# A change to a kernel

A Trainium2 kernel in raw Bass for eight cores. Each change is traced through the code before it is run; then its result is given, and at the end why.

## The inputs

The reference program's inputs, by name, type and shape, before any split over the cores:

~~~text
L0_attn_x: float32 [8, 2048, 1024]
L0_attn_Wqa: float32 [1024, 64]
L0_attn_Wqb: float32 [64, 1024]
L0_attn_Wkva: float32 [1024, 32]
L0_attn_Wkvb: float32 [32, 512]
L0_attn_Wout: float32 [1024, 1024]
L0_attn_bout: float32 [1024]
L0_ffn_wqkv: float32 [2, 1024, 1536]
L0_ffn_q_scale: float32 [2, 64]
L0_ffn_k_scale: float32 [2, 64]
L0_ffn_wo: float32 [2, 512, 1024]
L0_ffn_ln_g: float32 [2, 1024]
L0_ffn_ln_b: float32 [2, 1024]
L0_ffn_w1: float32 [2, 1024, 5460]
L0_ffn_b1: float32 [2, 5460]
L0_ffn_w2: float32 [2, 2730, 1024]
L0_ffn_b2: float32 [2, 1024]
L1_attn_Wq: float32 [1024, 1024]
L1_attn_Wk: float32 [1024, 1024]
L1_attn_Wv: float32 [1024, 1024]
L1_attn_proj: float32 [64, 256]
L1_attn_Wo: float32 [1024, 1024]
L1_attn_bo: float32 [1024]
L1_ffn_w1: float32 [4096, 1024]
L1_ffn_conv_w: float32 [4096, 1, 3]
L1_ffn_conv_b: float32 [4096]
L1_ffn_w2: float32 [1024, 4096]
~~~

## The kernel

This version passes the check below. Parts that the changes do not touch are left out, as marked.

~~~python
import contextlib
import numpy as np
import concourse.bass as bass
import concourse.mybir as mybir
from concourse.bass_utils import run_bass_kernel_spmd
F32 = mybir.dt.float32
BF16 = mybir.dt.float16
B16R = mybir.dt.bfloat16
I8 = mybir.dt.int8
AF = mybir.ActivationFunctionType
ALU = mybir.AluOpType
AX = mybir.AxisListType
MAGIC = 12582912.0
S = 2048
E = 1024
NCH = 8
SBUF_LO = 16512
# ... lines 18 to 45 left out
    fr = inv_freq[:, None] * pos[None, :]
    cos = np.cos(fr)
    sin = np.sin(fr)
# ... lines 49 to 58 left out
    half = np.arange(0, DH, 2, dtype=np.float64)
# ... lines 60 to 64 left out
    scale = base[:, None] ** power[None, :]
    scale = np.concatenate([scale, scale], 0)
# ... lines 67 to 69 left out
    t["xposAq"] = np.tile(8.0 * cosq * scale, (2, 1)).astype(np.float32)
    t["xposBq"] = np.tile(8.0 * sgn * sinq * scale, (2, 1)).astype(np.float32)
    t["xposAk"] = np.tile(cosq / scale, (2, 1)).astype(np.float32)
    t["xposBk"] = np.tile(sgn * sinq / scale, (2, 1)).astype(np.float32)
# ... lines 74 to 125 left out
    w["l0f_qs"] = _lstack([np.tile(qs[l], 2)[:, None].astype(np.float32) for l in range(2)])
    w["l0f_ks"] = _lstack([np.tile(ks[l], 2)[:, None].astype(np.float32) for l in range(2)])
    def _sw(vec):
        return np.concatenate([vec[32:], vec[:32]])
    w["l0f_qs_sw"] = _lstack([np.tile(_sw(qs[l]), 2)[:, None].astype(np.float32)
                              for l in range(2)])
    w["l0f_ks_sw"] = _lstack([np.tile(_sw(ks[l]), 2)[:, None].astype(np.float32)
                              for l in range(2)])
# ... lines 134 to 176 left out
class Prog:
    def __init__(self):
        nc = bass.Bass("TRN2", target_bir_lowering=False)
        self.nc = nc
        self.dr = {}
        for name, shape, dt in DRAM_SPECS:
            self.dr[name] = nc.dram_tensor(name, list(shape), dt, kind="ExternalInput").ap()
# ... lines 184 to 190 left out
        self.pA = nc.alloc_psum_tensor("pA", [128, 2048], F32)
        self.pB = nc.alloc_psum_tensor("pB", [128, 2048], F32)
# ... lines 193 to 203 left out
    def sb(self, name, cols, dt, off, rows=128):
        size = cols * mybir.dt.size(dt)
        assert off % 32 == 0 and off + size <= SBUF_HI, (name, off, size)
        return self.nc.alloc_sbuf_tensor_at(name, [rows, cols], dt, offset=off)
    def memory(self):
        off = SBUF_LO
# ... lines 210 to 219 left out
        self.c_blkb = take("c_blkb", 128, BF16)
# ... lines 221 to 227 left out
        self.bias = {}
# ... lines 229 to 232 left out
        self.off_sca = off
        self.SCa = take("SCa", S, BF16)
        self.SCb = take("SCb", S, BF16)
        self.SC1 = take("SC1", S, F32)
        self.SC2 = take("SC2", S, F32)
        self.off_sc3 = off
        self.SC3 = take("SC3", S, F32)
        self.SC4 = take("SC4", S, F32)
        self.off_row = off
# ... lines 242 to 248 left out
        R = lambda k: self.base + k
        sb = self.sb
# ... lines 251 to 259 left out
        self.qlat = self.SCb
# ... lines 261 to 274 left out
        self.aRS = [sb(f"aRS{i}", 512, F32, R(114688 + 2048 * i)) for i in range(2)]
        self.aMX = [sb(f"aMX{i}", 8, BF16, R(118784 + 32 * i)) for i in range(4)]
        self.wob = sb("wob", 8 * E, BF16, self.off_sca)
# ... lines 278 to 285 stand in the diff
        self.tabA = sb("tabA", S, F32, R(147712))
        self.tabB = self.SC4
        self.fATT = [sb(f"fATT{c}", S, BF16, R(33024 + 4096 * c)) for c in range(4)]
# ... lines 289 to 292 left out
        self.fwob = sb("fwob", 4 * E, BF16, self.off_row)
# ... lines 294 to 301 left out
        self.W1F = [sb(f"W1F{i}", 1408, BF16, self.off_sca + 2816 * i if i < 14 else R(147712 + 2816 * (i - 14)))
# ... lines 303 to 306 left out
        self.fres = [sb(f"fres{i}", 512, F32, self.off_row + 2048 * i) for i in range(4)]
# ... lines 308 to 317 left out
        self.cVT = [sb(f"cVT{t}", 1536, BF16, R(98304 + 3072 * t)) for t in range(16)]
# ... lines 319 to 363 left out
    def semaphores(self):
# ... lines 365 to 387 left out
        self.at_na = s("at_na")
        self.at_out = s("at_out")
# ... lines 390 to 408 stand in the diff
        self.c_wv = s("c_wv")
        self.c_z = s("c_z")
# ... lines 411 to 417 stand in the diff
        self.la_q = s("la_q")
        self.la_ka = s("la_ka")
# ... lines 420 to 463 left out
        self.h_x = [self.f[f"ff_in{i}"] for i in range(4)]
        self.h_x0 = 256
# ... lines 466 to 472 stand in the diff
        self.h_o = s("h_o")
    def join(self, e):
# ... lines 475 to 518 left out
    def vector_program(self, v):
        v.wait_ge(self.s_const, 9 * 16)
        for dst, src in ((self.c_onesmb, self.c_onesm), (self.c_blkb, self.c_blkf), (self.c_e0b, self.c_e0),
                         (self.c_id16, self.c_ident)):
            v.tensor_copy(dst[:], src[:]).then_inc(self.s_cast, 1)
# ... lines 524 to 646 left out
        for t, src in ((self.c_ident, "ident"), (self.c_ones, "ones_col"), (self.c_onesm, "ones_mat"),
                       (self.c_blkf, "blk_mat"), (self.c_e0, "e0_mat"), (self.c_bias, "cbias"),
                       (self.bias["l0a_bout"], "l0a_bout")):
# ... lines 650 to 695 left out
        for tt in range(16):
# ... lines 697 to 719 left out
        sc = (self.SCa, self.SCb)
# ... lines 721 to 733 left out
        sc = (self.SCa, self.SCb)
# ... lines 735 to 749 left out
        sc = (self.SCa, self.SCb)
# ... lines 751 to 778 left out
        for tt in range(16):
# ... lines 780 to 788 left out
        pA, pB = self.pA, self.pB
# ... lines 790 to 811 left out
        for tt in range(16):
# ... lines 813 to 817 left out
        pA, pB = self.pA, self.pB
# ... lines 819 to 834 left out
        for tt in range(16):
# ... lines 836 to 839 left out
    def aattn_pe(self, t):
        pA, pB = self.pA, self.pB
        units, groups = self.aunits(), self.agroups()
        maxima = {u[0]: u[6] for u in units if u[7]}
        for what, k in self.aorder(units, groups):
# ... lines 845 to 866 left out
            elif what == "st":
                n, h, qt, first, last, entries = groups[k]
                s0 = 512 * (k % 2)
# ... lines 870 to 891 left out
    def aattn_act(self, s):
# ... lines 893 to 903 left out
        for k, (n, h, qt, first, last, entries) in enumerate(groups):
            since = 0 if first else since + 1
            s0 = 512 * (k % 2)
# ... lines 907 to 910 left out
            s.activation(self.aPT[k % 4][:, 0:width], self.pB[:, s0:s0 + width], AF.Exp,
                         scale=0.125).then_inc(self.at_exp, 1)
# ... lines 913 to 915 left out
    def aattn_dve(self, v):
        pA, pB = self.pA, self.pB
        units, groups = self.aunits(), self.agroups()
        for what, k in self.aorder(units, groups):
            if what == "scores":
                n, h, b, c0, c1, col, count, last = units[k]
                s0 = 1024 * (k % 2)
# ... lines 923 to 953 left out
    def aout_pe(self, t):
        self.wmean_pe(t)
        t.wait_ge(self.ao_w, 16)
        for oc in range(8):
# ... lines 958 to 962 left out
            for c in range(NCH):
                for nb in range(4):
                    i = t.matmul(pt[:, 512 * nb:512 * (nb + 1)], self.wob[:, E * c + 128 * oc:E * c + 128 * (oc + 1)],
                                 self.aATT[c][:, 512 * nb:512 * (nb + 1)], start=(c == 0), stop=(c == NCH - 1))
            i.then_inc(self.ao_pe, 1)
    def aout_dve(self, v):
        self.wmean_dve(v)
        for oc in range(8):
            pt = self.pA if oc % 2 == 0 else self.pB
            v.wait_ge(self.tin_in[oc % 4], 80 + 16 * (oc // 4))
            x = self.X[oc]
            v.wait_ge(self.ao_pe, oc + 1)
# ... lines 975 to 983 stand in the diff
                q.dma_start(self.park_int[c], self.INT[c][:, 1:1 + S]).then_inc(self.fpk, 16)
            q.wait_ge(self.fpk, 128)
    def fx0_act(self, s, l):
        f = self.f
# ... lines 988 to 1136 stand in the diff
        f, b0 = self.f, self.f_before[l]
        pA, pB = self.pA, self.pB
        wins = self.fwindows()
        def scores(n, qs4):
# ... lines 1141 to 1144 left out
            s0 = 1024 * (k % 2)
            if k >= 2:
                t.wait_ge(f["sp_dve"], b0["sp_dve"] + k - 1)
            q = self.QF[h][:, 512 * w + 128 * qs4:512 * w + 128 * qs4 + 128]
            if w > 0:
                key = 512 * (w - 1) + 128 * qs4
                t.matmul(pA[:, s0:s0 + 512], q, self.KF[h][:, key:key + 512], start=True, stop=False)
                t.matmul(pA[:, s0:s0 + 128], self.c_id16[:], self.c_dn16[:], start=False, stop=True)
                t.matmul(pA[:, s0 + 512:s0 + 640], q, self.KF[h][:, key + 512:key + 640], start=True, stop=False)
                m = t.matmul(pA[:, s0 + 512:s0 + 640], self.c_id16[:], self.c_up16[:], start=False, stop=True)
            else:
                n1 = 128 * (qs4 + 1)
                t.matmul(pA[:, s0:s0 + n1], q, self.KF[h][:, 0:n1], start=True, stop=False)
                m = t.matmul(pA[:, s0 + n1 - 128:s0 + n1], self.c_id16[:], self.c_up16[:], start=False, stop=True)
            m.then_inc(f["sp_pe"], 1)
        def row(n):
            if n >= len(wins):
                return
            t.wait_ge(f["sp_dve"], b0["sp_dve"] + 4 * n + 4)
            if n >= 1:
                t.wait_ge(f["row"], b0["row"] + n)
# ... lines 1166 to 1168 left out
            m.then_inc(f["tp"], 1)
        def scores_t(n, g, kk):
            h, w = wins[n]
            c0 = 512 * (kk % 2)
            if g == 0:
                t.wait_ge(f["row"], b0["row"] + n + 1)
            if kk >= 2:
                t.wait_ge(f["fexp"], b0["fexp"] + kk - 1)
# ... lines 1177 to 1181 left out
            m.then_inc(f["fqk"], 1)
# ... lines 1183 to 1216 left out
    def fattn_act(self, s, l):
        f, b0 = self.f, self.f_before[l]
        pB = self.pB
# ... lines 1220 to 1230 left out
        for n, (h, w) in enumerate(wins):
            for g, grp in enumerate(self.fgroups(w)):
                c0 = 512 * (kk % 2)
# ... lines 1234 to 1243 left out
        f, b0 = self.f, self.f_before[l]
        pA, pB = self.pA, self.pB
# ... lines 1246 to 1262 left out
            v.tensor_copy(self.QF[h][64:65, 512 * w:512 * (w + 1)], pB[0:1, 1536:2048]).then_inc(f["row"], 1)
# ... lines 1264 to 1279 left out
            v.tensor_copy(self.fO[n % 2][:], pB[:, 1024:1536]).then_inc(f["fev"], 1)
    def fattn_pool(self, g, l):
        f, b0 = self.f, self.f_before[l]
# ... lines 1283 to 1289 left out
    def ffn_sp(self, q, l):
        f, b0 = self.f, self.f_before[l]
        dst = self.fstash(l)[1]
# ... lines 1293 to 1307 left out
    def ffn_pe(self, t, l):
        f, b0 = self.f, self.f_before[l]
        pA, pB = self.pA, self.pB
        t.wait_ge(f["w1f"], b0["w1f"] + 256)
        for tt in range(4):
# ... lines 1313 to 1333 left out
            for oc in range(8):
                n = 8 * tt + oc
                c0 = 512 * (oc % 2)
# ... lines 1337 to 1345 left out
    def ffn_act(self, s, l):
        f, b0 = self.f, self.f_before[l]
        bg = self.bias["l0f_b1g"]
        for tt in range(4):
            for j in range(22):
# ... lines 1351 to 1353 left out
                s.wait_ge(f["ff_g"], b0["ff_g"] + n + 1)
                if n >= 2:
                    s.wait_ge(f["ff_mul"], b0["ff_mul"] + n - 1)
                s.activation(self.fgl[n % 2][0:m, :], self.pA[0:m, col:col + 512], AF.Gelu,
                             bias=bg[0:m, 22 * l + j:22 * l + j + 1]).then_inc(f["ff_gelu"], 1)
            if l == 0:
                for oc in range(8):
                    n = 8 * tt + oc
                    s.wait_ge(f["ff_v"], b0["ff_v"] + n + 1)
                    s.copy(self.X0B[oc][:, 1 + 512 * tt:513 + 512 * tt], self.fout[n % 3][:]).then_inc(f["x0b"], 1)
    def ffn_dve(self, v, l):
        f, b0 = self.f, self.f_before[l]
        ba, b2 = self.bias["l0f_b1a"], self.bias["l0f_b2"]
        for tt in range(4):
            if tt >= 1:
                v.wait_ge(f["ff_o"], b0["ff_o"] + 8 * tt)
            for j in range(22):
# ... lines 1371 to 1373 left out
                v.wait_ge(f["ff_a"], b0["ff_a"] + n + 1)
                v.wait_ge(f["ff_gelu"], b0["ff_gelu"] + n + 1)
                v.scalar_tensor_tensor(self.GT[j][0:m, :], self.pA[0:m, col:col + 512],
                                       ba[0:m, 22 * l + j:22 * l + j + 1], self.fgl[n % 2][0:m, :], ALU.add,
                                       ALU.mult).then_inc(f["ff_mul"], 1)
            for oc in range(8):
                n = 8 * tt + oc
                c0 = 512 * (oc % 2)
                v.wait_ge(f["ff_o"], b0["ff_o"] + n + 1)
                v.wait_ge(f[f"ff_in{n % 4}"], b0[f"ff_in{n % 4}"] + 16 * (n // 4 + 1))
                if n >= 3:
                    v.wait_ge(f[f"ff_st{n % 3}"], b0[f"ff_st{n % 3}"] + 16 * (n // 3))
                    if l == 0:
                        v.wait_ge(f["x0b"], 8 + n - 2)
                v.scalar_tensor_tensor(self.fout[n % 3][:], self.pB[:, c0:c0 + 512], b2[:, 8 * l + oc:8 * l + oc + 1],
                                       self.fres[n % 4][:], ALU.add, ALU.add).then_inc(f["ff_v"], 1)
    def fin_sp(self, q):
        for c in range(NCH):
            q.dma_start(self.X[c][:], self.park_main[c]).then_inc(self.fin_x, 16)
        for c in range(NCH):
            if c >= 2:
                q.wait_ge(self.fin_v, c - 1)
            q.dma_start(self.FIN[c % 2][:], self.park_int[c]).then_inc(self.fin_f[c % 2], 16)
        q.wait_ge(self.fin_x, 128)
# ... lines 1398 to 1404 stand in the diff
            pt = self.pA if oc % 2 == 0 else self.pB
            v.wait_ge(self.tin_in[oc % 4], 112 + 16 * (oc // 4))
            x = self.X[oc]
            v.wait_ge(self.ao_pe, 8 + oc + 1)
            v.scalar_tensor_tensor(x[:], pt[:], self.bias["l1a_bo"][:, oc:oc + 1], x[:], ALU.add,
                                   ALU.add).then_inc(self.ao_v, 1)
    def fgroups(self, w):
# ... lines 1412 to 1417 left out
        if w > 0:
            g[2].append((1, 256, 0, 256, 384, up))
            g.append([(3, 0, 0, 512, 384, up)])
            g.append([(2, 0, 0, 384, 256, up), (0, 384, 0, 128, 384, up)])
        return g
    def aunits(self):
        out = []
        count = 0
        for n in range(64):
            h, qt = n // 4, n % 4
            for b in range(4 * qt, 4 * qt + 4):
                width = 128 * (b + 1)
                for half in range(2 if width > 1024 else 1):
                    c0, c1 = 1024 * half, min(width, 1024 * (half + 1))
# ... lines 1432 to 1446 left out
    def aorder(self, units, groups):
# ... lines 1448 to 1457 left out
        for k in range(-2, len(groups)):
            before = done
            while u < len(units) and cols < ahead[k + 2] + 9216:
                n, h, b, c0, c1, col, count, last = units[u]
# ... lines 1462 to 1474 left out
    def fpre_pool(self, g, l):
        f = self.f
        dr = self.dr
        g.dma_start(self.fwob[:].rearrange("p (c n) -> p c n", c=4),
                    dr["l0f_wo"][l].rearrange("(c p) n -> p c n", p=128)).then_inc(f["wob"], 16)
        for i in range(16):
            src = dr["l0f_w1a" if i < 8 else "l0f_w1g"][l]
# ... lines 1482 to 1492 left out
        for what, k in order:
# ... lines 1494 to 1499 left out
    def fwl_sp(self, q, l):
        f, b0 = self.f, self.f_before[l]
        src, dst = self.fstash(l)
# ... lines 1503 to 1519 left out
        f, b0 = self.f, self.f_before[l]
# ... lines 1521 to 1532 left out
        f, b0 = self.f, self.f_before[l]
        pA, pB = self.pA, self.pB
# ... lines 1535 to 1546 left out
        def sums(k):
            s0 = 1024 * (k % 2)
            if k >= 2:
                t.wait_ge(f["wl_v"], b0["wl_v"] + at["var", k - 2])
            for half in range(2):
                for x, c0, e in ((self.x16, s0, 1), (self.sq16, s0 + 512, 2)):
                    t.wait_ge(f["wl_c"], b0["wl_c"] + 4 * k + 2 * half + e)
                    for c in range(4 * half, 4 * half + 4):
                        m = t.matmul(pB[:, c0:c0 + 512], self.c_onesmb[:], x[:, 512 * c:512 * (c + 1)],
                                     start=(c == 0), stop=(c == 7))
            m.then_inc(f["wl_s"], 1)
# ... lines 1558 to 1567 left out
        f, b0 = self.f, self.f_before[l]
# ... lines 1569 to 1605 left out
        f, b0 = self.f, self.f_before[l]
        pA, pB = self.pA, self.pB
        order, at = self.fsteps()
        sem, n0 = f["wl_v"], b0["wl_v"]
        bc = lambda x: x[:].rearrange("p (o t) -> p o t", o=1).to_broadcast([128, 4, 512])
        four = lambda x: x[:].rearrange("p (c t) -> p c t", c=4)
        for what, k in order:
# ... lines 1613 to 1652 left out
        w2 = self.dr["l0f_w2"][l]
# ... lines 1654 to 1663 left out
        buf, src = self.wsum_piece(k, c)
        s.dma_start(buf, src).then_inc(self.ws_in[c % 2], 16)
    def wsum_act(self, s, k, c):
        buf, src = self.wsum_piece(k, c)
# ... lines 1668 to 1677 left out
        for k, col in enumerate((self.scol1, self.scol2)):
# ... lines 1679 to 1681 left out
        for col in (self.scol1, self.scol2):
# ... lines 1683 to 1692 left out
        dr = self.dr
# ... lines 1694 to 1697 left out
        for dst, nm in ((self.wqbn, "l0a_Wqb_n"), (self.wqbs, "l0a_Wqb_s"), (self.wkbn, "l0a_Wkvb_k_n"),
                        (self.wkbs, "l0a_Wkvb_k_s"), (self.wkbv, "l0a_Wkvb_v")):
# ... lines 1700 to 1714 left out
        for what, k in order:
# ... lines 1716 to 1750 left out
        pA, pB = self.pA, self.pB
        order, at = self.xsteps()
        def sums(k):
            s0 = 1024 * (k % 2)
            if k >= 2:
                t.wait_ge(self.x_v, at["var", k - 2])
            for x, c0, e in ((self.xb16, s0, 1), (self.xsq16, s0 + 512, 2)):
                t.wait_ge(self.x_c, 2 * k + e)
                for c in range(8):
                    m = t.matmul(pA[:, c0:c0 + 512], self.c_onesmb[:], x[:, 512 * c:512 * (c + 1)],
                                 start=(c == 0), stop=(c == 7))
            m.then_inc(self.x_s, 1)
# ... lines 1763 to 1777 left out
        pA, pB = self.pA, self.pB
# ... lines 1779 to 1782 left out
        for what, k in order:
# ... lines 1784 to 1841 left out
        for what, k in (("dev", 0), ("dev", 1), ("round", 0), ("dev", 2), ("round", 1), ("dev", 3), ("round", 2),
                        ("round", 3)):
# ... lines 1844 to 1859 left out
        for hc in range(32):
# ... lines 1861 to 1871 left out
        for hc in range(32):
# ... lines 1873 to 1884 left out
    def gate_act(self, s):
# ... lines 1886 to 1894 left out
        for hc in range(32):
# ... lines 1896 to 1898 left out
            s.activation(self.TAP[hc % 2][:], self.H[hc % 2][:, 0:S], AF.Identity, scale=self.convw[:, hc:hc + 1],
                         bias=cb[:, hc:hc + 1]).then_inc(self.g_a, 1)
# ... lines 1901 to 1924 left out
        for hc in range(32):
# ... lines 1926 to 1941 left out
        pA, pB = self.pA, self.pB
        for nb in range(4):
# ... lines 1944 to 1954 left out
        for nb in range(4):
# ... lines 1956 to 1964 left out
        for dst, c0 in ((self.DGS, 16), (self.DGI, 0)):
# ... lines 1966 to 1974 left out
    def down_sp(self, q):
        def conv(m):
            qu, j = m // 8, m % 8
# ... lines 1978 to 1980 left out
        def residual(n):
            qu, oc = n // 8, n % 8
            q.dma_start(self.xres[n % 4][:], self.park_main[oc][:, 512 * qu:512 * (qu + 1)]).then_inc(self.h_x[n % 4], 16)
# ... lines 1984 to 1987 left out
        for m in range(40):
# ... lines 1989 to 1992 left out
            if n >= 0:
                qu, oc = n // 8, n % 8
                q.wait_ge(self.h_o, n + 1)
                q.dma_start(self.y_out[128 * oc:128 * (oc + 1), 512 * qu:512 * (qu + 1)],
# ... lines 1997 to 2000 left out
            q.wait_ge(self.h_st[i], self.h_st0[i] + 16 * ((34 - i) // 3))
    def down_act(self, s):
# ... lines 2003 to 2009 stand in the diff
        def rounded(m):
            qu, j = m // 8, m % 8
            x = self.SL[m % 2]
# ... lines 2013 to 2020 stand in the diff
                            ALU.add).then_inc(self.h_q, 1)
        for m in range(8):
            rounded(m)
        for n in range(32):
            if n + 8 < 32:
                rounded(n + 8)
            qu = n // 8
            b = n % 8
            pt, c0 = (self.pA, 512 * b) if b < 4 else (self.pB, 512 * (b - 4))
# ... lines 2030 to 2032 left out
            v.scalar_tensor_tensor(self.yo[n % 3][:], pt[:, c0:c0 + 512], iw, self.INV2BC[:, 512 * qu:512 * (qu + 1)],
                                   ALU.mult, ALU.mult).then_inc(self.h_e, 1)
    def down_pool(self, g):
        for n in range(32):
            g.wait_ge(self.h_e, n + 1)
            g.wait_ge(self.h_x[n % 4], self.h_x0 + 16 * (n // 4 + 1))
            g.tensor_tensor(self.yo[n % 3][:], self.yo[n % 3][:], self.xres[n % 4][:], ALU.add).then_inc(self.h_o, 1)
    def down_pe(self, t):
        t.wait_ge(self.g_w2, 32)
        for n in range(32):
            qu, oc = n // 8, n % 8
            pt, c0 = (self.pA, 512 * oc) if oc < 4 else (self.pB, 512 * (oc - 4))
            if n >= 8:
# ... lines 2046 to 2052 stand in the diff
    def unpark_sp(self, q, n0):
        for c in range(NCH):
# ... lines 2055 to 2059 left out
    def aload_pool(self, g):
        g.dma_start(self.wob[:].rearrange("p (c n) -> p c n", c=8),
                    self.dr["l0a_Wout"].rearrange("(c p) n -> p c n", p=128)).then_inc(self.ao_w, 16)
    def aout_sp(self, q):
        self.unpark_sp(q, 64)
    def ternary_sp(self, q, k0, k1):
# ... lines 2066 to 2069 left out
        def load(k):
            q.dma_start(self.wstg[k % 3][:], piece(self.dr["l1f_w1"], self.dr["l1f_w2"], k)).then_inc(self.wq_in[k % 3], 16)
# ... lines 2072 to 2082 left out
    def ternary_act(self, s, k):
        x = self.wstg[k % 3]
        col = self.scol1 if k < 32 else self.scol2
        s.wait_ge(self.wq_in[k % 3], 16 * (k // 3 + 1))
        s.activation(x[:], x[:], AF.Identity, scale=col[:, 0:1], bias=self.c_bias[:, 1:2]).then_inc(self.wq_a, 1)
# ... lines 2088 to 2091 left out
    def ternary_pool(self, g, k):
# ... lines 2093 to 2095 left out
        g.tensor_scalar(self.wout[k % 2][:], self.wstg[k % 3][:], -MAGIC, None, ALU.add).then_inc(self.wq_g, 1)
    def cload_pool(self, g):
        g.memset(self.PD[:], 0.0).then_inc(self.c_z, 1)
        for dst, nm, sem in ((self.WQ, "l1a_Wq", self.c_wq), (self.WK, "l1a_Wk", self.c_wk)):
            g.dma_start(dst[:].rearrange("p (c n) -> p c n", c=8),
                        self.dr[nm].rearrange("(c p) n -> p c n", p=128)).then_inc(sem, 16)
        g.wait_ge(self.c_z, 1)
        g.dma_start(self.PD[0:64, 0:256], self.dr["l1a_proj"]).then_inc(self.c_prj, 16)
        g.dma_start(self.PD[64:128, 256:512], self.dr["l1a_proj"]).then_inc(self.c_prj, 16)
    def cqkv_pool(self, g):
        g.dma_start(self.WV[:].rearrange("p (c n) -> p c n", c=8),
                    self.dr["l1a_Wv"].rearrange("(c p) n -> p c n", p=128)).then_inc(self.c_wv, 16)
        for k in range(40):
# ... lines 2109 to 2115 stand in the diff
            w = self.WQ if k < 8 else self.WK
            pt = self.pA if k % 2 == 0 else self.pB
# ... lines 2118 to 2143 left out
    def cqkv_dve(self, v):
# ... lines 2145 to 2150 left out
        for k in range(32):
            tt, half = k // 2, k % 2
            pt, col = (self.pA, 512 * (k % 8)) if k % 8 < 4 else (self.pB, 512 * (k % 8 - 4))
            dst = self.cVT[tt][:, 768 * half:768 * (half + 1)].rearrange("p (g c) -> p g c", c=64)
            src = pt[:, col:col + 512].rearrange("p (g c) -> p g c", c=64)
            v.wait_ge(self.c_pe, 17 + k)
            v.tensor_copy(dst[:, 0::3, :], src[:, 0::2, :]).then_inc(self.c_pv, 1)
            v.tensor_copy(dst[:, 2::3, :], src[:, 1::2, :]).then_inc(self.c_pv, 1)
# ... lines 2159 to 2174 left out
    def clin_pe(self, t):
        pA, pB = self.pA, self.pB
# ... lines 2177 to 2188 left out
        for s in self.lsteps():
# ... lines 2190 to 2204 left out
            if 0 <= w < 64:
# ... lines 2206 to 2209 left out
                for j in range(2):
                    c0 = 1024 * half + 512 * j
# ... lines 2212 to 2245 left out
    def clin_act(self, s_):
        pA, pB = self.pA, self.pB
        s = s_
        for n in self.lsteps():
            if n >= 12 and (n - 12) % 8 == 0 and n < 76:
# ... lines 2251 to 2254 left out
                for hd in range(2):
                    dst = self.KVZ[p % 2][:, 512 * hd:512 * (hd + 1)].rearrange("p (f c) -> p f c", c=64)
# ... lines 2257 to 2278 left out
        p, half = w // 8, w // 4 % 2
# ... lines 2280 to 2287 left out
        pA, pB = self.pA, self.pB
# ... lines 2289 to 2319 left out
    def cout_pool(self, g):
        g.dma_start(self.WO[:].rearrange("p (c n) -> p c n", c=8),
                    self.dr["l1a_Wo"].rearrange("(c p) n -> p c n", p=128)).then_inc(self.c_wq, 16)
    def cout_pe(self, t):
        t.wait_ge(self.c_wq, 32)
        for oc in range(8):
# ... lines 2326 to 2328 left out
            for c in range(NCH):
                for nb in range(4):
# ... lines 2331 to 2336 stand in the diff
        _PROG_CACHE[0] = Prog()
    return _PROG_CACHE[0]
def kernel(**inputs):
# ... lines 2340 to 2344 left out
    for core in range(8):
        m = {}
        for name, shape, dt in DRAM_SPECS:
            if name == "x_in":
                m[name] = x[core]
            elif name in tabs:
# ... lines 2351 to 2353 left out
        in_maps.append(m)
# ... lines 2355 to 2357 left out
~~~

## The check

Each version is built for the chip and then run in the instruction-level simulator with its race detector on. The run must end, and the outputs must be finite and agree with the reference within bounds. A version can fail by a data race, a semaphore race, a deadlock, NaN or inf, wrong values, a read of memory that it has not written, or a refusal by the build. The simulator fills memory that was never written with NaN and refuses most reads of bytes that still belong to an earlier tile. The race detector takes semaphore waits and drains, with what follows from them, as order. Queue order serves between TensorE's matmuls and transposes, except in the row-tile case below; on another engine it does not order a compute instruction's write after an earlier compute instruction's read, whatever the distance. It also counts as data races, when nothing orders them, two engines on one PSUM bank and 32-partition quadrant, reads included; two matmuls from different row tiles of one tiling mode into one bank and quadrant; and two Pool instructions in which different Q7 cores both read or both write the same 16 partitions, the cores being counted from each operand's start partition. A wait on an engine's compute instruction covers its earlier compute instructions. Most reads of SBUF or PSUM bytes last written under another tensor's name are refused, padding included.

## Change 1, to the kernel above

~~~diff
--- before.py
+++ after.py
@@ -278,8 +278,12 @@
         self.INT = [sb(f"INT{c}", 2052, F32, R(65536 + 8224 * c)) for c in n8]
         self.X0B = [sb(f"X0B{c}", 2052, BF16, R(4128 * c)) for c in n8]
         self.XLD = sb("XLD", S, F32, R(65536))
-        self.wst = [sb(f"wst{i}", 2048, F32, R(33024 + 8192 * i)) for i in range(2)]
-        self.wsb = [sb(f"wsb{i}", 2048, BF16, R(49408 + 4096 * i)) for i in range(2)]
+        self.wqkv = sb("wqkv", 8 * 1536, BF16, R(33024))
+        self.qraw = [sb(f"qraw{i}", E, F32, self.off_sca + 4096 * i) for i in range(3)]
+        self.qswp = [sb(f"qswp{i}", E, F32, self.off_sca + 12288 + 4096 * i) for i in range(3)]
+        self.qnrm = [sb(f"qnrm{i}", E, F32, self.off_sca + 24576 + 4096 * i) for i in range(2)]
+        self.qsq = sb("qsq", E, BF16, self.off_row)
+        self.qrot = [sb(f"qrot{i}", E, BF16, self.off_row + 2048 + 2048 * i) for i in range(3)]
         self.QF = [sb(f"QF{h}", S, BF16, R(57600 + 4096 * h), rows=128) for h in range(8)]
         self.KF = [sb(f"KF{h}", S, BF16, R(90368 + 4096 * h), rows=128) for h in range(8)]
         self.fVT = [sb(f"fVT{t}", 768, BF16, R(123136 + 1536 * t)) for t in range(16)]
@@ -390,19 +394,20 @@
         self.ao_w = s("ao_w")
         self.ao_pe = s("ao_pe")
         self.ao_v = s("ao_v")
-        one = dict(x0b=8, wq0=48, wq1=48, wqc0=3, wqc1=3, qk_pe=8, nrm_pe=8, qk_act=32, qk_dve=40, qk_sw=512,
-                   qk_add=8, tab=64, v_pe=32, v_cp=64, v_one=40, sp_pe=128, sp_dve=128, tp=32, fqk=144,
-                   fexp=144, fpv=144, fna=64, ff_a=88, ff_g=88, ff_gelu=88, ff_mul=88, ff_o=32, ff_v=32, row=32,
-                   fev=32, fat=32, wob=16, w1f=256, w1s=80, w1t=176, w2=64, xin=64, xst=64, wl_pe=32, wl_v=63,
-                   wl_c=16, wl_s=4, wl_r=8, wl_g=4, wl_n=32, ff_in0=128, ff_in1=128, ff_in2=128, ff_in3=128,
-                   ff_st0=176, ff_st1=176, ff_st2=160)
+        one = dict(x0b=8, v_one=40, sp_pe=128, sp_dve=128, tp=32, fqk=144, fexp=144, fpv=144, fna=64, ff_a=88,
+                   ff_g=88, ff_gelu=88, ff_mul=88, ff_o=32, ff_v=32, row=32, fev=32, fat=32, wob=16, w1f=256,
+                   w1s=80, w1t=176, w2=64, xin=64, xst=64, wl_pe=32, wl_v=63, wl_c=16, wl_s=4, wl_r=8, wl_g=4,
+                   wl_n=32, ff_in0=128, ff_in1=128, ff_in2=128, ff_in3=128, ff_st0=176, ff_st1=176, ff_st2=160,
+                   wqq=16, wqr=16, q_pe=16, n_pe=16, q_act=64, q_dve=64, q_add=16, sw0=384, sw1=320, sw2=320,
+                   tq0=192, tq1=160, tq2=160, tab0=64, tab1=64, v_pe=16, v_cp=32)
         self.f = {n: s(n) for n in one}
         self.f_before = [{n: 0 for n in one}, one]
         self.x0z = s("x0z")
         self.fpk = s("fpk")
         self.wl_z = s("wl_z")
         self.fin_x = s("fin_x")
-        self.fin_f = [s("fin_f0"), s("fin_f1")]
+        self.fin_f = [self.f["tq0"], self.f["tq1"]]
+        self.fin_f0 = [2 * one["tq0"], 2 * one["tq1"]]
         self.fin_v = s("fin_v")
         self.c_wq = s("c_wq")
         self.c_wk = s("c_wk")
@@ -411,7 +416,6 @@
         self.c_pe = s("c_pe")
         self.c_ev = s("c_ev")
         self.c_ea = s("c_ea")
-        self.c_one = s("c_one")
         self.c_prj = s("c_prj")
         self.c_pv = s("c_pv")
         self.la_k = s("la_k")
@@ -466,7 +470,6 @@
         self.h_st = [self.f[f"ff_st{i}"] for i in range(3)]
         self.h_st0 = [2 * one[f"ff_st{i}"] for i in range(3)]
         self.h_a = s("h_a")
-        self.h_m = s("h_m")
         self.h_q = s("h_q")
         self.h_pe = s("h_pe")
         self.h_e = s("h_e")
@@ -975,9 +978,14 @@
             v.scalar_tensor_tensor(x[:], pt[:], self.bias["l0a_bout"][:, oc:oc + 1], x[:], ALU.add,
                                    ALU.add).then_inc(self.ao_v, 1)
     def fx0_pool(self, g, l):
+        f = self.f
         if l == 0:
             for c in range(NCH):
                 g.memset(self.X0B[c][:, 0:1], 0.0).then_inc(self.x0z, 1)
+        dst = self.wqkv[:].rearrange("p (c n) -> p c n", c=8)
+        src = self.dr["l0f_wqkv"][l].rearrange("(c p) n -> p c n", p=128)
+        g.dma_start(dst[:, :, 0:512], src[:, :, 0:512]).then_inc(f["wqq"], 16)
+        g.dma_start(dst[:, :, 512:1536], src[:, :, 512:1536]).then_inc(f["wqr"], 16)
     def fx0_sp(self, q, l):
         if l == 0:
             for c in range(NCH):
@@ -988,149 +996,6 @@
         if l == 0:
             for c in range(NCH):
                 s.copy(self.X0B[c][:, 1:1 + S], self.INT[c][:, 1:1 + S]).then_inc(f["x0b"], 1)
-    def fqkv_sp(self, q, l):
-        f, b0, dr = self.f, self.f_before[l], self.dr
-        wv = dr["l0f_wqkv"][l].rearrange("(c p) n -> p c n", p=128)
-        def weights(b):
-            i = b % 2
-            if b >= 2:
-                q.wait_ge(f[f"wqc{i}"], b0[f"wqc{i}"] + b // 2)
-            q.dma_start(self.wst[i][:].rearrange("p (c n) -> p c n", c=8),
-                        wv[:, :, 256 * b:256 * (b + 1)]).then_inc(f[f"wq{i}"], 16)
-        weights(0)
-        weights(1)
-        for ch in range(8):
-            if ch % 4 == 0:
-                a, b = ("xposAq", "xposBq") if ch == 0 else ("xposAk", "xposBk")
-                if ch == 4:
-                    q.wait_ge(f["qk_dve"], b0["qk_dve"] + 20)
-                q.dma_start(self.tabA[:], dr[a]).then_inc(f["tab"], 16)
-                q.dma_start(self.tabB[:], dr[b]).then_inc(f["tab"], 16)
-            q.wait_ge(f["qk_act"], b0["qk_act"] + 4 * ch + 1)
-            if ch >= 1:
-                q.wait_ge(f["qk_add"], b0["qk_add"] + ch)
-            for to, fr in ((0, 32), (32, 0), (64, 96), (96, 64)):
-                q.dma_start(self.SC3[to:to + 32, :], self.SC2[fr:fr + 32, :]).then_inc(f["qk_sw"], 16)
-            q.wait_ge(f["qk_sw"], b0["qk_sw"] + 64 * (ch + 1))
-            if ch % 2 == 1 and ch // 2 + 2 < 6:
-                weights(ch // 2 + 2)
-        q.wait_ge(f["tab"], b0["tab"] + 64)
-    def fqkv_pool(self, g, l):
-        f, b0 = self.f, self.f_before[l]
-        for tt in range(16):
-            g.memset(self.fVT[tt][:].rearrange("p (g c) -> p g c", c=192)[:, :, 64:128], 1.0).then_inc(f["v_one"], 1)
-        g.wait_ge(f["v_one"], b0["v_one"] + 16)
-        for h in range(8):
-            g.memset(self.QF[h][64:128, :], 0.0).then_inc(f["v_one"], 1)
-            g.memset(self.KF[h][64:128, :], 0.0).then_inc(f["v_one"], 1)
-        for h in range(8):
-            g.wait_ge(f["v_one"], b0["v_one"] + 32 + h)
-            g.memset(self.KF[h][64:65, :], 1.0).then_inc(f["v_one"], 1)
-        g.wait_ge(f["v_one"], b0["v_one"] + 40)
-        for ch in range(8):
-            g.wait_ge(f["qk_dve"], b0["qk_dve"] + 5 * ch + 3)
-            g.tensor_tensor(self.SCb[:], self.SC2[:], self.SC3[:], ALU.add).then_inc(f["qk_add"], 1)
-    def fqkv_pe(self, t, l):
-        f, b0 = self.f, self.f_before[l]
-        pA, pB = self.pA, self.pB
-        for ch in range(8):
-            b = ch // 2
-            i = b % 2
-            pQ, pN = (pA, pB) if ch % 2 == 0 else (pB, pA)
-            if ch % 2 == 0:
-                t.wait_ge(f[f"wqc{i}"], b0[f"wqc{i}"] + b // 2 + 1)
-            if ch >= 1:
-                t.wait_ge(f["qk_dve"], b0["qk_dve"] + 5 * (ch - 1) + 1)
-            for c in range(NCH):
-                off = 1 if c < 4 else 0
-                w0 = 256 * c + 128 * (ch % 2)
-                for nb in range(4):
-                    m = t.matmul(pQ[:, 512 * nb:512 * (nb + 1)], self.wsb[i][:, w0:w0 + 128],
-                                 self.X0B[c][:, off + 512 * nb:off + 512 * nb + 512],
-                                 start=(c == 0), stop=(c == NCH - 1))
-            m.then_inc(f["qk_pe"], 1)
-            t.wait_ge(f["qk_act"], b0["qk_act"] + 4 * ch + 2)
-            for nb in range(4):
-                m = t.matmul(pN[:, 512 * nb:512 * (nb + 1)], self.c_blkb[:],
-                             self.SCa[:, 512 * nb:512 * (nb + 1)], start=True, stop=True)
-            m.then_inc(f["nrm_pe"], 1)
-        t.wait_ge(f["qk_dve"], b0["qk_dve"] + 36)
-        for half in range(2):
-            t.wait_ge(f[f"wqc{half}"], b0[f"wqc{half}"] + 3)
-            for tt in range(16):
-                k = 16 * half + tt
-                col = 512 * (tt % 4)
-                if k >= 4:
-                    t.wait_ge(f["v_cp"], b0["v_cp"] + 2 * (k - 3))
-                for c in range(NCH):
-                    off = 1 if c < 4 else 0
-                    m = t.matmul(pA[:, col:col + 256], self.X0B[c][:, off + 128 * tt:off + 128 * tt + 128],
-                                 self.wsb[half][:, 256 * c:256 * (c + 1)], start=(c == 0), stop=(c == NCH - 1))
-                m.then_inc(f["v_pe"], 1)
-    def fqkv_act(self, s, l):
-        f, b0 = self.f, self.f_before[l]
-        def weights(b):
-            s.wait_ge(f["wq0"], b0["wq0"] + 16 * (b // 2 + 1))
-            if b >= 2:
-                s.wait_ge(f["qk_pe"], b0["qk_pe"] + 2 * (b - 1))
-            s.copy(self.wsb[0][:], self.wst[0][:]).then_inc(f["wqc0"], 1)
-        weights(0)
-        for ch in range(8):
-            pQ = self.pA if ch % 2 == 0 else self.pB
-            if ch == 3:
-                weights(2)
-            s.wait_ge(f["qk_pe"], b0["qk_pe"] + ch + 1)
-            if ch >= 1:
-                s.wait_ge(f["qk_add"], b0["qk_add"] + ch)
-                s.wait_ge(f["nrm_pe"], b0["nrm_pe"] + ch)
-            s.copy(self.SC2[:], pQ[:]).then_inc(f["qk_act"], 1)
-            s.activation(self.SCa[:], pQ[:], AF.Square).then_inc(f["qk_act"], 1)
-            s.wait_ge(f["qk_dve"], b0["qk_dve"] + 5 * ch + 1)
-            s.activation(self.SC1[:], self.SC1[:], AF.Ln).then_inc(f["qk_act"], 1)
-            s.wait_ge(f["qk_act"], b0["qk_act"] + 4 * ch + 3)
-            s.activation(self.SC1[:], self.SC1[:], AF.Exp, scale=-0.5).then_inc(f["qk_act"], 1)
-        weights(4)
-    def fqkv_dve(self, v, l):
-        f, b0 = self.f, self.f_before[l]
-        def weights(b):
-            v.wait_ge(f["wq1"], b0["wq1"] + 16 * (b // 2 + 1))
-            if b >= 3:
-                v.wait_ge(f["qk_pe"], b0["qk_pe"] + 2 * (b - 1))
-            v.tensor_copy(self.wsb[1][:], self.wst[1][:]).then_inc(f["wqc1"], 1)
-        weights(1)
-        for ch in range(8):
-            pN = self.pB if ch % 2 == 0 else self.pA
-            q = ch < 4
-            sc = self.bias["l0f_qs" if q else "l0f_ks"]
-            sw = self.bias["l0f_qs_sw" if q else "l0f_ks_sw"]
-            out = self.QF[2 * ch:2 * ch + 2] if q else self.KF[2 * ch - 8:2 * ch - 6]
-            if ch == 5:
-                weights(3)
-            v.wait_ge(f["nrm_pe"], b0["nrm_pe"] + ch + 1)
-            if ch >= 1:
-                v.wait_ge(f["qk_dve"], b0["qk_dve"] + 5 * ch)
-            v.tensor_scalar(self.SC1[:], pN[:], 5.4e-20, None, ALU.max).then_inc(f["qk_dve"], 1)
-            v.wait_ge(f["qk_sw"], b0["qk_sw"] + 64 * (ch + 1))
-            v.wait_ge(f["tab"], b0["tab"] + (32 if q else 64))
-            v.scalar_tensor_tensor(self.SC2[:], self.SC2[:], sc[:, l:l + 1], self.tabA[:], ALU.mult,
-                                   ALU.mult).then_inc(f["qk_dve"], 1)
-            v.scalar_tensor_tensor(self.SC3[:], self.SC3[:], sw[:, l:l + 1], self.tabB[:], ALU.mult,
-                                   ALU.mult).then_inc(f["qk_dve"], 1)
-            v.wait_ge(f["qk_add"], b0["qk_add"] + ch + 1)
-            v.wait_ge(f["qk_act"], b0["qk_act"] + 4 * ch + 4)
-            for half in range(2):
-                v.tensor_tensor(out[half][0:64, :], self.SCb[64 * half:64 * (half + 1), :],
-                                self.SC1[64 * half:64 * (half + 1), :], ALU.mult).then_inc(f["qk_dve"], 1)
-        weights(5)
-        v.wait_ge(f["v_one"], b0["v_one"] + 40)
-        for half in range(2):
-            for tt in range(16):
-                col = 512 * (tt % 4)
-                v.wait_ge(f["v_pe"], b0["v_pe"] + 16 * half + tt + 1)
-                v.tensor_copy(self.fVT[tt][:, 384 * half:384 * (half + 1)].rearrange("p (g c) -> p g c", c=64)[:, 0::3, :],
-                              self.pA[:, col:col + 256].rearrange("p (g c) -> p g c", c=64)[:, 0::2, :]).then_inc(f["v_cp"], 1)
-                v.tensor_copy(self.fVT[tt][:, 384 * half:384 * (half + 1)].rearrange("p (g c) -> p g c", c=64)[:, 2::3, :],
-                              self.pA[:, col:col + 256].rearrange("p (g c) -> p g c", c=64)[:, 1::2, :]).then_inc(f["v_cp"], 1)
     def fwindows(self):
         return [(h, w) for h in range(8) for w in range(4)]
     def fattn_pe(self, t, l):
@@ -1398,7 +1263,7 @@
     def fin_dve(self, v):
         v.wait_ge(self.fin_x, 128)
         for c in range(NCH):
-            v.wait_ge(self.fin_f[c % 2], 16 * (c // 2 + 1))
+            v.wait_ge(self.fin_f[c % 2], self.fin_f0[c % 2] + 16 * (c // 2 + 1))
             v.tensor_tensor(self.X[c][:], self.X[c][:], self.FIN[c % 2][:], ALU.add).then_inc(self.fin_v, 1)
     def cout_dve(self, v):
         for oc in range(8):
@@ -2003,7 +1868,7 @@
         for m in range(32):
             s.wait_ge(self.h_in[m % 4], self.h_in0 + 16 * (m // 4 + 1))
             if m >= 2:
-                s.wait_ge(self.h_q, m - 1)
+                s.wait_ge(self.h_q, 2 * m - 2)
             s.activation(self.SL[m % 2][:], self.CI[m % 4][:], AF.Silu).then_inc(self.h_a, 1)
     def down_dve(self, v):
         iw = self.scol2[:, 1:2]
@@ -2013,8 +1878,8 @@
             x4 = x[:].rearrange("p (h t) -> p h t", h=4)
             v.wait_ge(self.h_a, m + 1)
             v.tensor_tensor(x4, x4, self.SCL2BC[:, 512 * qu:512 * (qu + 1)].rearrange("p (o t) -> p o t", o=1)
-                            .to_broadcast([128, 4, 512]), ALU.mult).then_inc(self.h_m, 1)
-            v.wait_ge(self.h_m, m + 1)
+                            .to_broadcast([128, 4, 512]), ALU.mult).then_inc(self.h_q, 1)
+            v.wait_ge(self.h_q, 2 * m + 1)
             if qu >= 2 and j == 0:
                 v.wait_ge(self.h_pe, 8 * (qu - 1))
             v.tensor_scalar(self.SQ[qu % 2][:, 2048 * j:2048 * (j + 1)], x[:], MAGIC, -MAGIC, ALU.add,
@@ -2046,7 +1911,7 @@
                 t.wait_ge(self.h_e, n - 7)
             for hc in range(32):
                 if oc == 0 and hc % 4 == 0:
-                    t.wait_ge(self.h_q, 8 * qu + hc // 4 + 1)
+                    t.wait_ge(self.h_q, 2 * (8 * qu + hc // 4 + 1))
                 m = t.matmul(pt[:, c0:c0 + 512], self.W2Q[hc][:, 128 * oc:128 * (oc + 1)],
                              self.SQ[qu % 2][:, 512 * hc:512 * (hc + 1)], start=(hc == 0), stop=(hc == 31))
             m.then_inc(self.h_pe, 1)
@@ -2109,7 +1974,7 @@
             self.ternary_pool(g, k)
         g.wait_ge(self.c_pe, 16)
         for tt in range(16):
-            g.memset(self.cVT[tt][:].rearrange("p (g c) -> p g c", c=192)[:, :, 64:128], 1.0).then_inc(self.c_one, 1)
+            g.memset(self.cVT[tt][:].rearrange("p (g c) -> p g c", c=192)[:, :, 64:128], 1.0)
     def cqkv_pe(self, t):
         for k in range(16):
             oc = k % 8
@@ -2331,6 +2196,175 @@
                     i = t.matmul(pt[:, 512 * nb:512 * (nb + 1)], self.WO[:, E * c + 128 * oc:E * c + 128 * (oc + 1)],
                                  self.cATT[c][:, 512 * nb:512 * (nb + 1)], start=(c == 0), stop=(c == NCH - 1))
             i.then_inc(self.ao_pe, 1)
+    def fqsteps(self):
+        act, dve = [], []
+        for u in range(16):
+            act += [("raw", u), ("sq", u)]
+            if u >= 1:
+                act += [("ln", u - 1), ("exp", u - 1)]
+        act += [("ln", 15), ("exp", 15)]
+        for u in range(18):
+            if u < 16:
+                dve.append(("max", u))
+            if 1 <= u < 17:
+                dve += [("cos", u - 1), ("sin", u - 1)]
+            if u >= 2:
+                dve.append(("mul", u - 2))
+        return act, dve, {x: n + 1 for n, x in enumerate(act)}, {x: n + 1 for n, x in enumerate(dve)}
+    def fqkv_sp(self, q, l):
+        f, b0 = self.f, self.f_before[l]
+        act, dve, na, nd = self.fqsteps()
+        def tables(n):
+            a, b = ("xposAq", "xposBq") if n < 2 else ("xposAk", "xposBk")
+            i = n % 2
+            for dst, src in ((self.tabA, a), (self.tabB, b)):
+                q.dma_start(dst[:, 1024 * i:1024 * (i + 1)],
+                            self.dr[src][:, 1024 * i:1024 * (i + 1)]).then_inc(f[f"tab{i}"], 16)
+        def heads(u):
+            w, half, ch = u // 8, u // 4 % 2, u % 4
+            out = (self.QF, self.KF)[w]
+            i = u % 3
+            q.wait_ge(f["q_dve"], b0["q_dve"] + nd["mul", u])
+            for k in range(2):
+                q.dma_start(out[2 * ch + k][0:64, 1024 * half:1024 * (half + 1)],
+                            self.qrot[i][64 * k:64 * (k + 1), :]).then_inc(f[f"tq{i}"], 16)
+        tables(0)
+        tables(1)
+        for u in range(16):
+            i = u % 3
+            q.wait_ge(f["q_act"], b0["q_act"] + na["raw", u])
+            if u >= 3:
+                q.wait_ge(f["q_add"], b0["q_add"] + u - 2)
+            for to, fr in ((0, 32), (32, 0), (64, 96), (96, 64)):
+                q.dma_start(self.qswp[i][to:to + 32, :], self.qraw[i][fr:fr + 32, :]).then_inc(f[f"sw{i}"], 16)
+            if u in (6, 10):
+                q.wait_ge(f["q_dve"], b0["q_dve"] + nd["sin", u - 3])
+                tables(u // 4 + 1)
+            if u >= 3:
+                heads(u - 3)
+        for u in (13, 14, 15):
+            heads(u)
+        for i in range(3):
+            q.wait_ge(f[f"tq{i}"], b0[f"tq{i}"] + 32 * ((18 - i) // 3))
+    def fqkv_pool(self, g, l):
+        f, b0 = self.f, self.f_before[l]
+        act, dve, na, nd = self.fqsteps()
+        heads = self.QF + self.KF
+        for u in range(16):
+            i = u % 3
+            if u >= 1:
+                g.wait_ge(f["q_add"], b0["q_add"] + u)
+            g.memset(heads[u][64:128, :], 0.0).then_inc(f["v_one"], 1)
+            g.wait_ge(f["v_one"], b0["v_one"] + u + 1)
+            g.wait_ge(f["q_dve"], b0["q_dve"] + nd["sin", u])
+            if u >= 3:
+                g.wait_ge(f[f"tq{i}"], b0[f"tq{i}"] + 32 * (u // 3))
+            g.tensor_tensor(self.qrot[i][:], self.qraw[i][:], self.qswp[i][:], ALU.add).then_inc(f["q_add"], 1)
+        g.wait_ge(f["q_add"], b0["q_add"] + 16)
+        for h in range(8):
+            g.memset(self.KF[h][64:65, :], 1.0).then_inc(f["v_one"], 1)
+        g.wait_ge(f["v_one"], b0["v_one"] + 24)
+        for tt in range(16):
+            g.memset(self.fVT[tt][:].rearrange("p (g c) -> p g c", c=192)[:, :, 64:128], 1.0).then_inc(f["v_one"], 1)
+    def fqkv_pe(self, t, l):
+        f, b0 = self.f, self.f_before[l]
+        pA, pB = self.pA, self.pB
+        act, dve, na, nd = self.fqsteps()
+        def sums(u):
+            s0 = 1024 * (u % 2)
+            t.wait_ge(f["q_act"], b0["q_act"] + na["sq", u])
+            if u >= 2:
+                t.wait_ge(f["q_dve"], b0["q_dve"] + nd["max", u - 2])
+            for nb in range(2):
+                m = t.matmul(pB[:, s0 + 512 * nb:s0 + 512 * (nb + 1)], self.c_blkb[:],
+                             self.qsq[:, 512 * nb:512 * (nb + 1)], start=True, stop=True)
+            m.then_inc(f["n_pe"], 1)
+        for u in range(16):
+            w, half, ch = u // 8, u // 4 % 2, u % 4
+            s0 = 1024 * (u % 2)
+            if u == 0:
+                t.wait_ge(f["wqq"], b0["wqq"] + 16)
+            if u == 8:
+                t.wait_ge(f["wqr"], b0["wqr"] + 16)
+            if u >= 2:
+                t.wait_ge(f["q_act"], b0["q_act"] + na["sq", u - 2])
+            for c in range(NCH):
+                off = 1024 * half + (1 if c < 4 else 0)
+                w0 = 1536 * c + 512 * w + 128 * ch
+                for nb in range(2):
+                    m = t.matmul(pA[:, s0 + 512 * nb:s0 + 512 * (nb + 1)], self.wqkv[:, w0:w0 + 128],
+                                 self.X0B[c][:, off + 512 * nb:off + 512 * nb + 512],
+                                 start=(c == 0), stop=(c == NCH - 1))
+            m.then_inc(f["q_pe"], 1)
+            if u >= 1:
+                sums(u - 1)
+        sums(15)
+        for tt in range(16):
+            c0 = 512 * (tt % 4)
+            if tt < 4:
+                t.wait_ge(f["q_act"], b0["q_act"] + na["sq", 14 + tt // 2])
+            else:
+                t.wait_ge(f["v_cp"], b0["v_cp"] + 2 * (tt - 3))
+            for c in range(NCH):
+                off = 128 * tt + (1 if c < 4 else 0)
+                m = t.matmul(pA[:, c0:c0 + 512], self.X0B[c][:, off:off + 128],
+                             self.wqkv[:, 1536 * c + 1024:1536 * c + 1536], start=(c == 0), stop=(c == NCH - 1))
+            m.then_inc(f["v_pe"], 1)
+    def fqkv_act(self, s, l):
+        f, b0 = self.f, self.f_before[l]
+        act, dve, na, nd = self.fqsteps()
+        for n, (what, u) in enumerate(act):
+            x = self.qnrm[u % 2]
+            pQ = self.pA[:, 1024 * (u % 2):1024 * (u % 2 + 1)]
+            if what == "raw":
+                s.wait_ge(f["q_pe"], b0["q_pe"] + u + 1)
+                if u >= 3:
+                    s.wait_ge(f["q_add"], b0["q_add"] + u - 2)
+                i = s.copy(self.qraw[u % 3][:], pQ)
+            elif what == "sq":
+                if u >= 1:
+                    s.wait_ge(f["n_pe"], b0["n_pe"] + u)
+                i = s.activation(self.qsq[:], pQ, AF.Square)
+            elif what == "ln":
+                s.wait_ge(f["q_dve"], b0["q_dve"] + nd["max", u])
+                i = s.activation(x[:], x[:], AF.Ln)
+            else:
+                s.wait_ge(f["q_act"], b0["q_act"] + n)
+                i = s.activation(x[:], x[:], AF.Exp, scale=-0.5)
+            i.then_inc(f["q_act"], 1)
+        for tt in range(16):
+            c0 = 512 * (tt % 4)
+            dst = self.fVT[tt][:].rearrange("p (g c) -> p g c", c=64)
+            src = self.pA[:, c0:c0 + 512].rearrange("p (g c) -> p g c", c=64)
+            s.wait_ge(f["v_pe"], b0["v_pe"] + tt + 1)
+            s.copy(dst[:, 0::3, :], src[:, 0::2, :]).then_inc(f["v_cp"], 1)
+            s.copy(dst[:, 2::3, :], src[:, 1::2, :]).then_inc(f["v_cp"], 1)
+    def fqkv_dve(self, v, l):
+        f, b0 = self.f, self.f_before[l]
+        act, dve, na, nd = self.fqsteps()
+        for n, (what, u) in enumerate(dve):
+            w, half, i = u // 8, u // 4 % 2, u % 3
+            x = self.qnrm[u % 2]
+            sc = self.bias[("l0f_qs", "l0f_ks")[w]][:, l:l + 1]
+            sw = self.bias[("l0f_qs_sw", "l0f_ks_sw")[w]][:, l:l + 1]
+            if what == "max":
+                v.wait_ge(f["n_pe"], b0["n_pe"] + u + 1)
+                if u >= 2:
+                    v.wait_ge(f["q_dve"], b0["q_dve"] + nd["mul", u - 2])
+                m = v.tensor_scalar(x[:], self.pB[:, 1024 * (u % 2):1024 * (u % 2 + 1)], 5.4e-20, None, ALU.max)
+            elif what == "cos":
+                v.wait_ge(f[f"sw{i}"], b0[f"sw{i}"] + 64 * (u // 3 + 1))
+                v.wait_ge(f[f"tab{half}"], b0[f"tab{half}"] + 32 * (w + 1))
+                m = v.scalar_tensor_tensor(self.qraw[i][:], self.qraw[i][:], sc,
+                                           self.tabA[:, 1024 * half:1024 * (half + 1)], ALU.mult, ALU.mult)
+            elif what == "sin":
+                m = v.scalar_tensor_tensor(self.qswp[i][:], self.qswp[i][:], sw,
+                                           self.tabB[:, 1024 * half:1024 * (half + 1)], ALU.mult, ALU.mult)
+            else:
+                v.wait_ge(f["q_add"], b0["q_add"] + u + 1)
+                v.wait_ge(f["q_act"], b0["q_act"] + na["exp", u])
+                m = v.tensor_tensor(self.qrot[i][:], self.qrot[i][:], x[:], ALU.mult)
+            m.then_inc(f["q_dve"], 1)
 _PROG_CACHE = {}
 def get_prog():
     if 0 not in _PROG_CACHE:
~~~

### Trace

1. Hunks in order.
 - Memory: `wst`/`wsb` go; `wqkv` F16 at R(33024), `qraw`, `qswp`, `qnrm` from `off_sca`, `qsq`, `qrot` from `off_row`.
 - Semaphores: `one` drops the old qkv names and adds `wqq`, `wqr`, `q_pe`, `n_pe`, `q_act`, `q_dve`, `q_add`, `sw0..2`, `tq0..2`, `tab0/1`; `fin_f` borrows `tq0/tq1` with offsets; `c_one` and `h_m` go.
 - `fx0_pool`: two casting DMAs into `wqkv`.
 - The old `fqkv_*` methods go.
 - `fin_dve`: offset on its wait.
 - `down_*`: `h_m` folds into `h_q`, two increments per piece.
 - `cqkv_pool`: memset without an increment.
 - New `fqsteps` and `fqkv_sp/pool/pe/act/dve` in units of 1024 columns, with pA and pB halves as slots.

2. Memory. `wqkv` is 8*1536*2 = 24576 bytes, 33024 to 57600, exactly where `QF[0]` starts. From `off_sca`, `SCa`, `SCb`, `SC1`, `SC2`, `SC3` take 4096+4096+8192+8192+8192 = 32768 bytes, if `take` packs them; `qraw` 12288 + `qswp` 12288 + `qnrm` 8192 = 32768, so `tabB = self.SC4` begins just after. `qsq` and `qrot` take 2048+6144 = 8192 bytes from `off_row`, the size of `fwob`. No overlap inside the new set. The hand-over from earlier holders, `fpre_pool` among the later ones, rests on `join`, whose body is left out.

3. Weight loads. The DMAs start on `g` and convert to F16; the Trainium skill's page on DMA ties a cast to the GpSimd path, which is the one used. PE waits `wqq` 16 at u=0 and `wqr` 16 at u=8; columns 0:512 are Q, 512:1536 are K and V. `w0 = 1536 * c + 512 * w + 128 * ch` at u=8 is 1536c+512, inside the second load. Closed by `t.wait_ge(f["wqr"], b0["wqr"] + 16)`.

4. `down_*`. `h_q` now rises twice per m: 2m+1 after the multiply, 2m+2 after the rounding. ACT for m=2 waits 2, the rounding of m=0; m=31 waits 60, the rounding of m=29. DVE waits `2 * m + 1`. PE waits `2 * (8 * qu + hc // 4 + 1)`, for qu=0, hc=0 that is 2. All three agree.

5. Counts in `one`. `v_one`: 16 heads + 8 + 16 = 40. `q_act`: 16 units of raw, sq, ln, exp = 64. `q_dve`: 16 of max, cos, sin, mul = 64. `sw0`: 6 units of 64 = 384, `sw1` 5*64 = 320. `tq0`: 6*32 = 192. `tab0`: two loads of 32 = 64. `v_cp`: 32. `fin_f0` = 2*192 and 2*160 matches two layers of `tq0` and `tq1`. Nothing is off here.

6. PE and ACT at the start. PE: q(0), q(1), sums(0), q(2), sums(1), q(3). ACT list: raw0=1, sq0=2, raw1=3, sq1=4, ln0=5, exp0=6, raw2=7, sq2=8, ln1=9, exp1=10. Does PE and ACT alone form a cycle? sums(0) waits `q_act` 2; sq1 waits `n_pe` 1; q(2) waits `q_act` 2 and sums(1) waits 4. Each is met by earlier work. `qsq` is rewritten only after `n_pe` ≥ u, and the pA slot only after sq of u-2, which covers raw. These two streams move until they need DVE: ln0 needs max0.

7. The DVE list, from the loop of `fqsteps`.
 - u=0: `dve.append(("max", u))` gives max0, number 1.
 - u=1: max1 = 2, then `("cos", u - 1), ("sin", u - 1)` gives cos0 = 3, sin0 = 4.
 - u=2: max2 = 5, cos1 = 6, sin1 = 7, and then `dve.append(("mul", u - 2))` gives mul0 = 8.
 - u=3: max3 = 9, cos2 = 10, sin2 = 11, mul1 = 12.
 - Middle, u=8: max8 = 29, cos7, sin7, mul6 = 32.
 - u=15: max15 = 57, cos14, sin14, mul13 = 60; the end is cos15, sin15, mul14, mul15 = 64.

8. max0 waits `n_pe` 1, max1 `n_pe` 2; cos0 waits `tab0` 32, which SP issues before its first wait on `q_act`, and `sw0` 64, which SP issues after `q_act` 1, both with no wait on DVE; sin0 follows. After these four, `q_dve` can reach 4. Next is max2: `v.wait_ge(f["n_pe"], b0["n_pe"] + u + 1)` and then, since u ≥ 2, `v.wait_ge(f["q_dve"], b0["q_dve"] + nd["mul", u - 2])`. For u=2 this asks `q_dve` ≥ nd["mul", 0] = 8.
 Can something else raise `q_dve` from 4 to 8? Its only printed increment is `m.then_inc(f["q_dve"], 1)` at the foot of this same DVE loop, and numbers 5 to 8 are max2 itself, cos1, sin1 and mul0, all behind the wait in DVE's own stream. The semaphore is new with this change, so a left-out line has no reason to raise it.
 The wait is therefore for an instruction three places later on the engine that waits. It cannot be met.

9. Is the arithmetic of nd a misreading, for instance 0-based? `{x: n + 1 for n, x in enumerate(dve)}` makes mul0, at index 7, equal 8. Even one less would exceed 4. For a middle trip, max8 asks nd["mul", 6] = 32 while the previous entries reach only 28. The same three-place gap holds for every u from 2 to 15. The wait guards `qnrm[u % 2]`, whose previous contents mul of u-2 still reads, so the order of the list and the guard contradict each other.

10. What stands still with DVE. Pool adds unit 0 (`q_add` 1 after `q_dve` 4), then waits nd["sin", 1] = 7. ACT runs ln0, exp0, raw2, then sq2 (`n_pe` 2), ln1, exp1, raw3 (`q_add` 1, `q_pe` 4). PE issues sums(2) after q(3), for pB slot 0 after max0. ACT goes on to sq3, which needs `n_pe` 3 and gets it, then ln2 waits for max2, number 5. SP stops at u=3 in `heads(0)`, waiting for mul0. No stream can release another.

11. Does anything fail before this? The Pool memsets on `heads[u][64:128]` start at partition 64 and the adds at 0, so Q7 cores differ; the waits on `q_add` and `v_one` separate them. V's ACT copies and Pool's ones memset touch disjoint columns of `fVT`. Operands: ACT and DVE read PSUM, Pool only SBUF. DVE's two SBUF tensor inputs start at partition 0, in one quadrant, which is the Vector rule on the Trainium skill's page. The layer-0 entry to fqkv depends on `join`, left out, and no printed line there points to an earlier fault.

12. Forecast. The self-wait of max2 on mul0 is certain on every schedule, in layer 0, at the third unit. No race is shown earlier, and the build rules seen are met. The version should stop in a deadlock, with DVE at `q_dve` 4 waiting for 8.

Verdict before the run: it deadlocks (chance of passing: 2 in 100).

### Result

The version deadlocked.

~~~text
DeadlockException: Deadlock detected!
simulate(): machine quiescent with 5 timeline(s) still parked — deadlock:
  Core 0: DVE waits for an instruction of its own.
  Core 0: DVE is stuck at I-21688 (EventSemaphore, just before kernel.py:2354): q_dve (Sem175) is 4 and must be >= 8. DVE I-21689 (TensorScalarPtr, kernel.py:2354) would add 1, but comes 1 instruction after this wait, on the same engine; 123 more instructions would add to it.
  Core 0: SP is stuck at I-32220 (EventSemaphore, just before kernel.py:2229): q_dve (Sem175) is 4 and must be >= 8. DVE I-21689 (TensorScalarPtr, kernel.py:2354) would add 1, but comes 1 instruction after I-21688, where DVE is stuck; 123 more instructions would add to it.
  Core 0: ACT is stuck at I-27684 (EventSemaphore, just before kernel.py:2330): q_dve (Sem175) is 4 and must be >= 5. DVE I-21689 (TensorScalarPtr, kernel.py:2354) would add 1, but comes 1 instruction after I-21688, where DVE is stuck; 123 more instructions would add to it.
  Core 0: PL is stuck at I-31194 (EventSemaphore, just before kernel.py:2262): q_dve (Sem175) is 4 and must be >= 7. DVE I-21689 (TensorScalarPtr, kernel.py:2354) would add 1, but comes 1 instruction after I-21688, where DVE is stuck; 123 more instructions would add to it.
  Core 0: PE is stuck at I-5934 (EventSemaphore, just before kernel.py:2279): q_act (Sem174) is 12 and must be >= 16. ACT I-27685 (Activation, kernel.py:2330) would add 1, but comes 1 instruction after I-27684, where ACT is stuck; 115 more instructions would add to it.
~~~

## Trying a fix

Step 8 found this: DVE stands at `q_dve` 4 of 8 before max2, while number 8 is its own later mul0. ACT's 5, Pool's 7, SP's 8 and PE's `q_act` 16 follow from it. `fqsteps` must list mul of u-2 before max of u, keeping the guard of `qnrm`.

~~~diff
--- before.py
+++ after.py
@@ -2205,10 +2205,10 @@
         act += [("ln", 15), ("exp", 15)]
         for u in range(18):
+            if u >= 2:
+                dve.append(("mul", u - 2))
             if u < 16:
                 dve.append(("max", u))
             if 1 <= u < 17:
                 dve += [("cos", u - 1), ("sin", u - 1)]
-            if u >= 2:
-                dve.append(("mul", u - 2))
         return act, dve, {x: n + 1 for n, x in enumerate(act)}, {x: n + 1 for n, x in enumerate(dve)}
     def fqkv_sp(self, q, l):
~~~

mul0 becomes number 5 and max2 number 6, so the guard asks for 5, already issued; the total stays 64 and every reader takes its number from `nd`. mul of u-2 needs exp and the Pool add of u-2, which rest on max and sin of u-2, both listed earlier. No new cycle appears among the five streams. The remaining risk is a second fault beyond unit 2 or in the hand-over through left-out lines. Chance of passing: 80 in 100.

The patched version passed the check.

The pass confirms that listing mul of u-2 before max of u removes the deadlock; the patched version was not run on a chip. It cures the fault: the guard stays and now asks for an earlier entry. For u from 2 to 15 it adds no order that the guard did not already ask for: max of u had to wait for mul of u-2 in the failing list too, and cos and sin of u-1 stood behind max of u. The other printed waits on `nd` need no such mend.

## Why change 1 failed

A wait on a semaphore that only the waiting engine's instructions raise can be met only if the increments it counts come earlier in that engine's stream. Before the change the one `SC1` was guarded by `v.wait_ge(f["qk_dve"], b0["qk_dve"] + 5 * ch)`, and the last multiply of the previous chunk was number 5 * ch, just before it.

By the code, a chip would hang too. The Trainium skill's page on hangs names an unsatisfiable set of semaphore waits as a usual cause.

The trace in hindsight. Steps 7 and 8 decided it, and step 10 placed the stopping points of ACT, Pool and SP as the message shows them.

Step 9 holds as well: for u from 2 to 15 the failing list makes max of u number 4u - 3 and mul of u-2 number 4u. In the patched version mul of u-2 is number 4u - 3 and max of u number 4u - 2, so the guard asks for the entry just before.

The hand-over through `join` in steps 2 and 11 rested on left-out lines; the pass settles that for the check only.

To carry over. When an engine's work is software-pipelined from a list and a slot-reuse wait counts a semaphore that only that engine raises, compare the awaited entry's number with the waiting entry's: it must be smaller. Either the list puts the last read before the next write of that slot, or the slots must cover the distance between them.
